# A change to a kernel

A Trainium2 kernel in Tile. Each change is traced through the code before it is run; then its result is given, and at the end why.

## The inputs

The reference program's inputs, by name, type and shape:

~~~text
x: float32 [4, 1024, 256]
ctx_1024: float32 [4, 77, 256]
_lenS2: int32 [4]
L0_attn_ln_w: float32 [256]
L0_attn_ln_b: float32 [256]
L0_attn_Wq: float32 [256, 256]
L0_attn_Wk: float32 [256, 256]
L0_attn_Wv: float32 [256, 512]
L0_attn_conv_q: float32 [256, 4]
L0_attn_conv_k: float32 [256, 4]
L0_attn_conv_v: float32 [512, 4]
L0_attn_Wb: float32 [256, 4]
L0_attn_Wa: float32 [256, 4]
L0_attn_A_log: float32 [4]
L0_attn_dt_bias: float32 [4]
L0_attn_Wg: float32 [256, 512]
L0_attn_norm_w: float32 [128]
L0_attn_Wo: float32 [512, 256]
L0_xattn_Wq: float32 [256, 1024]
L0_xattn_Wk: float32 [256, 1024]
L0_xattn_Wv: float32 [256, 1024]
L0_xattn_Wo: float32 [1024, 256]
L0_xattn_q_norm_w: float32 [64]
L0_xattn_k_norm_w: float32 [64]
L0_ffn_router_w: float32 [8, 256]
L0_ffn_gate_w: float32 [8, 256, 512]
L0_ffn_gate_b: float32 [8, 512]
L0_ffn_up_w: float32 [8, 256, 512]
L0_ffn_up_b: float32 [8, 512]
L0_ffn_down_w: float32 [8, 512, 256]
L0_ffn_down_b: float32 [8, 256]
~~~

## The kernel

This version passes the check below. Parts that the changes do not touch are left out, as marked.

~~~python
from contextlib import ExitStack, contextmanager
from itertools import chain, islice
import numpy as np
import concourse.bass as bass
import concourse.tile as tile
from concourse import mybir
from concourse._compat import with_exitstack
F32 = mybir.dt.float32
I32 = mybir.dt.int32
AF = mybir.ActivationFunctionType
ALU = mybir.AluOpType
AX = mybir.AxisListType
PSUM = bass.MemoryType.PSUM
P = 128
B, T, D = 4, 1024, 256
NS = T // P
KC = D // P
H, HK, HV = 4, 64, 128
DV = H * HV
NCH = (2 * D + DV) // P
NQK = 2 * D // P
KCONV = 4
HALO = KCONV - 1
XH, XD, SC = 16, 64, 77
XC = XH * XD // P
HH = XH // 2
HS = HH * SC
NV = (HS + P - 1) // P
NE, FF = 8, 512
FC = FF // P
EPS = 1e-5
Q = 32
NQ = P // Q
NT = (2 * B * T + NE * (P - 1)) // P
STRIDE = B * T + P
NROW = NE * STRIDE + NE * P
NF = 24
assert NF * P <= 2 * B * (NS - 2) * P - NE * (P - 1)
DX = D + 4
EW = 2 * KC * FF
EV = FC * D
B_G, B_U, B_D = 0, NE * FF, 2 * NE * FF
C_LNW, C_LNB = 0, KC
C_CONV = 2 * KC
C_XQ = C_CONV + NCH * KCONV
C_XK = C_XQ + 1
C_GB = C_XK + 1
C_UB = C_GB + NE * FC
NCOLS = C_UB + NE * FC
R_ALOG, R_DT, R_NW = 0, H, 2 * H
NROWS = 2 * H + HV
K_ID, K_LE, K_GT, K_NGE, K_ONE = range(5)
NSQ = 5
N_POS, N_PART, N_HEAD = 0, SC, SC + 1
N_ROWS = N_HEAD + 2
N_LT = N_ROWS + 2 * H * 4
N_NUM = N_LT + NE * NE
N_FREE = N_NUM + NE
N_STEP = N_FREE + NE
N_UNIT = N_STEP + max(NT, B * T // P)
NNARROW = N_UNIT + Q * Q // 2
def _consts():
    k = np.arange(P)[:, None]
    c = np.arange(P)[None, :]
    sq = np.zeros((NSQ, P, P), np.float32)
    sq[K_ID] = k == c
    sq[K_LE] = k <= c
    sq[K_GT] = k > c
    sq[K_NGE] = -1.0 * (c >= k)
    sq[K_ONE] = 1.0
    narrow = np.zeros((P, NNARROW), np.float32)
    narrow[:, N_POS : N_POS + SC] = np.arange(SC)
    narrow[:, N_PART] = np.arange(P)
    narrow[:, N_HEAD : N_HEAD + 2] = k // XD == np.arange(2)
    for r in range(2):
        for n in range(2):
            c0 = N_ROWS + (2 * r + n) * 2 * H + n * H + 2 * r
            narrow[:, c0 : c0 + 2] = k // XD == np.arange(2)
    e = np.arange(NE)
    narrow[:, N_LT : N_LT + NE * NE] = (e[None, :] < e[:, None]).reshape(-1)
    narrow[:, N_NUM : N_NUM + NE] = e
    narrow[:, N_FREE : N_FREE + NE] = e * STRIDE - 1
    narrow[:, N_STEP:N_UNIT] = np.arange(N_UNIT - N_STEP) * P
    unit = np.eye(Q, dtype=np.float32).reshape(Q // 2, 2, Q)
    narrow[: P // 2, N_UNIT:] = unit[:, 0].reshape(-1)
    narrow[P // 2 :, N_UNIT:] = unit[:, 1].reshape(-1)
    return np.ascontiguousarray(sq.transpose(1, 0, 2)), narrow
@with_exitstack
def kernel_body(ctx: ExitStack, tc: tile.TileContext, a: dict, out: bass.AP):
    nc = tc.nc
    mm = nc.tensor.matmul
    def bc(ap, shape):
        return ap.to_broadcast(shape)
    const = ctx.enter_context(tc.tile_pool(name="const", bufs=1))
    banks = ExitStack()
    ps_pool = [banks.enter_context(tc.tile_pool(name="ps", bufs=8, space=PSUM))]
    def bank(name, tag="bank", bufs=None):
        kw = {} if bufs is None else {"bufs": bufs}
        return ps_pool[0].tile([P, 512], F32, tag=tag, name=name, **kw)
    def new_banks(name, bufs, **kw):
        banks.close()
        ps_pool[0] = banks.enter_context(tc.tile_pool(name=name, bufs=bufs, space=PSUM, **kw))
    sq = const.tile([P, NSQ, P], F32, name="sq")
    nc.sync.dma_start(out=sq, in_=a["consts"])
    nw = const.tile([P, N_UNIT], F32, name="nw")
    nc.sync.dma_start(out=nw, in_=a["narrow"][:, 0:N_UNIT])
    cols = const.tile([P, NCOLS], F32, name="cols")
    nc.sync.dma_start(out=cols, in_=a["cols"])
    rows = const.tile([P, NROWS], F32, name="rows")
    nc.sync.dma_start(out=rows, in_=a["rows"])
    ident, le, gt, nge, ones = (sq[:, n, :] for n in (K_ID, K_LE, K_GT, K_NGE, K_ONE))
    rw = const.tile([P, KC, NE], F32, name="rw")
    nc.scalar.dma_start(out=rw, in_=a["rwT"].rearrange("(c p) e -> p c e", p=P))
    nhalf = const.tile([P, XH], F32, name="nhalf")
    nc.gpsimd.memset(nhalf, -0.5)
    phalf = const.tile([P, B], F32, name="phalf")
    nc.gpsimd.memset(phalf, 0.5)
    xg = tc.dram_tile([NROW, DX], F32, name="xg")
    bd = tc.dram_tile([2 * NE * FC, P], F32, name="bd")
    pbr = bank("pbr")
    nc.tensor.transpose(pbr[0 : 2 * NE * FC, 0:P], cols[:, C_GB:NCOLS], ident)
    br = const.tile([2 * NE * FC, P], F32, name="br")
    nc.vector.tensor_copy(br, pbr[0 : 2 * NE * FC, 0:P])
    nc.sync.dma_start(out=bd, in_=br)
    zero = const.tile([P, 1, DX], F32, name="zero")
    nc.gpsimd.memset(zero, 0.0)
    nc.vector.tensor_scalar_add(zero[:, 0, D : D + 1], nw[:, N_PART : N_PART + 1], float(NS * B * P))
    nc.scalar.dma_start(
        out=xg[NE * STRIDE :, :].rearrange("(r p) d -> p r d", p=P), in_=bc(zero, [P, NE, DX])
    )
    ab = tc.dram_tile([2 * NQ * B * H, Q * Q], F32, name="ab")
    ub = tc.dram_tile([2 * NQ * B * H, Q * Q], F32, name="ub")
    xd = tc.dram_tile([NS * B * P + P, D], F32, name="xd")
    nc.scalar.dma_start(out=xd[NS * B * P :, :], in_=zero[:, 0, 0:D])
    def tokens(i, src=None):
        if src is None:
            return xd[i * B * P : (i + 1) * B * P, :].rearrange("(b p) d -> p b d", b=B)
        return src[:, i * P : (i + 1) * P, :].rearrange("b p d -> p b d")
    def rsqrt(pool, src, n, eps, scale, name):
        r = pool.tile([P, n], F32, tag=name, name=name, bufs=4)
        nc.vector.tensor_scalar(r, src, scale, eps, ALU.mult, ALU.add)
        nc.gpsimd.tensor_tensor(r, r, nhalf[:, :n], ALU.pow)
        return r
    def layernorm(pool, dst, src, name):
        st = pool.tile([P, 6], F32, tag=f"st{name}", name=f"st{name}", bufs=4)
        mv = pool.tile([P, 2], F32, tag=f"mv{name}", name=f"mv{name}", bufs=4)
        nc.vector.bn_stats(st, src)
        nc.vector.bn_aggr(mv, st)
        r = rsqrt(pool, mv[:, 1:2], 1, EPS, 1.0, f"rs{name}")
        nc.vector.tensor_scalar(dst, src, mv[:, 0:1], r, ALU.subtract, ALU.mult)
    def scales(pool, mv, n, name):
        r, nm = (pool.tile([P, n], F32, tag=f"{t}{name}", name=t, bufs=4) for t in ("rs", "nm"))
        nc.vector.tensor_scalar_add(r, mv[:, :, 1], EPS)
        nc.gpsimd.tensor_tensor(r, r, nhalf[:, :n], ALU.pow)
        nc.vector.scalar_tensor_tensor(nm, mv[:, :, 0], -1.0, r, ALU.mult, ALU.mult)
        return r, nm
    alone = set()
    @contextmanager
    def in_order(*engines):
        traced = nc.cur_bb.bb.instructions
        last = traced[-1]
        yield
        first = next(k for k in reversed(range(len(traced))) if traced[k] is last) + 1
        info = mybir.DependencyInfo(mybir.DependencyClass.NoSync, mybir.DependencyReason.DATA)
        behind, fixed = {}, {}
        for ins in list(traced[first:]):
            e = ins.engine
            if e in engines:
                free = ins.name in alone
                for other in {d.get(e) for d in ((fixed,) if free else (behind, fixed))} - {None}:
                    tc.add_manual_dep(ins, other, info, reason="in order")
                behind[e] = ins.name
                if not free:
                    fixed[e] = ins.name
    def interleave(*gens):
        gens = list(gens)
        while gens:
            for g in list(gens):
                if next(g, gens) is gens:
                    gens.remove(g)
    scan_scope, proj_scope = ExitStack(), ExitStack()
    wp = scan_scope.enter_context(tc.tile_pool(name="dw", bufs=1))
    wk = scan_scope.enter_context(tc.tile_pool(name="dwk", bufs=2))
    slab = scan_scope.enter_context(tc.tile_pool(name="dslab", bufs=3))
    pj = proj_scope.enter_context(tc.tile_pool(name="pj", bufs=1, side="right"))
    wqkv = pj.tile([P, KC, NCH * P], F32, name="wqkv")
    wba = pj.tile([P, KC, 2 * H], F32, name="wba")
    off = 0
    for name, n in (("L0_attn_Wq", D), ("L0_attn_Wk", D), ("L0_attn_Wv", DV)):
        nc.scalar.dma_start(
            out=wqkv[:, :, off : off + n], in_=a[name].rearrange("(c p) n -> p c n", p=P)
        )
        off += n
    nc.scalar.dma_start(out=wba, in_=a["wba"].rearrange("(c p) n -> p c n", p=P))
    wg = wp.tile([P, KC, DV], F32, name="wg")
    nc.scalar.dma_start(out=wg, in_=a["L0_attn_Wg"].rearrange("(c p) n -> p c n", p=P))
    wo = wp.tile([P, H, D], F32, name="wo")
    nc.scalar.dma_start(out=wo, in_=a["L0_attn_Wo"].rearrange("(h p) n -> p h n", p=P))
    pnw = bank("pnw")
    nc.tensor.transpose(pnw[:, 0:P], rows[:, R_NW : R_NW + HV], ident)
    nwc = wp.tile([P, 1], F32, name="nwc")
    nc.vector.tensor_scalar_mul(nwc, pnw[:, 0:1], HV**0.5)
    nc.vector.tensor_scalar_mul(
        wo.rearrange("p h n -> p (h n)"), wo.rearrange("p h n -> p (h n)"), nwc
    )
    nega = pj.tile([P, H], F32, name="nega")
    nc.scalar.activation(nega, rows[:, R_ALOG : R_ALOG + H], AF.Exp)
    nc.vector.tensor_scalar(nega, nega, 1e30, -1.0, ALU.min, ALU.mult)
    state = []
    for b in range(B):
        s = wp.tile([P, 2, HV], F32, tag=f"state{b}", name=f"state{b}")
        nc.gpsimd.memset(s, 0.0)
        state.append(s)
    padded = []
    for j in range(4):
        z = wp.tile([P, H, P], F32, tag=f"pad{j}", name=f"pad{j}")
        nc.vector.memset(z, 0.0)
        padded.append(z)
    before = []
    def convolve(dst, c, nT):
        w0 = C_CONV + c * KCONV
        for j in range(2):
            pp = bank("pp")
            for kc in range(KC):
                mm(
                    pp[:, 0 : 2 * (HALO + P)],
                    lhsT=wqkv[:, kc, c * P : (c + 1) * P],
                    rhs=nT[:, kc, 2 * j : 2 * j + 2, :].rearrange("p b t -> p (b t)"),
                    start=kc == 0,
                    stop=kc == KC - 1,
                )
            yield
            pre = pp[:, 0 : 2 * (HALO + P)].rearrange("p (b t) -> p b t", b=2)
            ch = dst[:, 2 * j : 2 * j + 2, :]
            nc.scalar.activation(ch, pre[:, :, 0:P], AF.Identity, scale=cols[:, w0 : w0 + 1])
            for n in range(1, KCONV):
                nc.vector.scalar_tensor_tensor(
                    ch, pre[:, :, n : n + P], cols[:, w0 + n : w0 + n + 1], ch, ALU.mult, ALU.add
                )
        nc.scalar.activation(dst, dst, AF.Silu)
    def project(i, made):
        made["x"] = xi = slab.tile([P, B, D], F32, tag="xi", name="xi", bufs=3)
        nc.sync.dma_start(out=xi, in_=tokens(i, a["x"]))
        nT = slab.tile([P, KC, B, HALO + P], F32, tag="nT", name="nT")
        if i:
            nc.gpsimd.tensor_copy(nT[:, :, :, 0:HALO], before[-1][:, :, :, P:])
        else:
            nc.gpsimd.memset(nT[:, :, :, 0:HALO], 0.0)
        before.append(nT)
        mv = slab.tile([P, B, 2], F32, tag="mva", name="mva")
        for b in range(B):
            st = slab.tile([P, 6], F32, tag="sta", name="sta", bufs=4)
# ... lines 253 to 256 left out
        for b in range(B):
            n = pj.tile([P, D], F32, tag="nrm", name="nrm", bufs=4)
            nc.scalar.activation(
                n, xi[:, b, :], AF.Identity, scale=rs[:, b : b + 1], bias=nm[:, b : b + 1]
            )
            nrm.append(n)
        for c in range(KC):
            pt = bank("pt")
            for b in range(B):
                nc.tensor.transpose(
                    pt[:, b * P : (b + 1) * P], nrm[b][:, c * P : (c + 1) * P], ident
                )
            yield
            nc.scalar.activation(
                nT[:, c, :, HALO:],
                pt.rearrange("p (b t) -> p b t", b=B),
                AF.Identity,
                scale=cols[:, C_LNW + c : C_LNW + c + 1],
                bias=cols[:, C_LNB + c : C_LNB + c + 1],
            )
        pb = bank("pb")
        pba = pb[:, 0 : B * 2 * H].rearrange("p (b n) -> p b n", b=B)
        for b in range(B):
            for kc in range(KC):
                mm(
                    pba[:, b, :],
                    lhsT=nT[:, kc, b, HALO:],
                    rhs=wba[:, kc, :],
                    start=kc == 0,
                    stop=kc == KC - 1,
                )
        yield
        def small(name):
            return slab.tile([P, B, H], F32, tag=name, name=name)
        beta, za, u, s, s2, p, g = (small(n) for n in ("beta", "za", "u", "s", "s2", "p", "g"))
        nc.scalar.activation(beta, pba[:, :, 0:H], AF.Exp, scale=-1.0)
        nc.vector.tensor_tensor(
            za,
            pba[:, :, H : 2 * H],
            bc(rows[:, R_DT : R_DT + H].unsqueeze(1), [P, B, H]),
            ALU.add,
        )
        nc.vector.tensor_scalar_add(beta, beta, 1.0)
        nc.vector.reciprocal(beta, beta)
        nc.vector.scalar_tensor_tensor(u, za, -1.0, za, ALU.mult, ALU.max)
        nc.scalar.activation(u, u, AF.Exp, scale=-1.0)
        nc.vector.tensor_scalar_add(s, u, 2.0)
        nc.vector.reciprocal(s, s)
        nc.vector.tensor_tensor(s, s, u, ALU.mult)
        nc.vector.tensor_tensor(s2, s, s, ALU.mult)
        nc.vector.tensor_scalar_mul(p, s2, 1.0 / 17)
        for k in (15, 13, 11, 9, 7, 5, 3):
            nc.vector.scalar_tensor_tensor(p, p, 1.0 / k, s2, ALU.add, ALU.mult)
        nc.vector.scalar_tensor_tensor(p, p, 1.0, s, ALU.add, ALU.mult)
        nc.vector.tensor_scalar_max(za, za, 0.0)
        nc.vector.scalar_tensor_tensor(g, p, 2.0, za, ALU.mult, ALU.add)
        nc.vector.tensor_tensor(g, g, bc(nega.unsqueeze(1), [P, B, H]), ALU.mult)
        nc.vector.tensor_scalar_max(g, g, -1e30)
        kq = [slab.tile([P, 2, B, P], F32, tag=f"kq{r}", name="kq", bufs=3) for r in range(2)]
        pss = bank("pss")
        for r in range(2):
            for n in range(2):
                yield from convolve(kq[r][:, n], (1 - n) * 2 + r, nT)
                sqr = wk.tile([P, B, P], F32, tag="sqr", name="sqr", bufs=3)
                nc.scalar.activation(sqr, kq[r][:, n], AF.Square)
                yield
                o = N_ROWS + (2 * r + n) * 2 * H
                mm(
                    pss[0 : 2 * H, :],
                    lhsT=nw[:, o : o + 2 * H],
                    rhs=sqr.rearrange("p b t -> p (b t)"),
                    start=r == 0 and n == 0,
                    stop=r == 1 and n == 1,
                )
        yield
        ssT = wk.tile([P, B, P], F32, tag="sqr", name="ssT", bufs=3)
        nc.scalar.copy(ssT[0 : 2 * H].rearrange("p b t -> p (b t)"), pss[0 : 2 * H, :])
        pss = bank("psst")
        for b in range(B):
            nc.tensor.transpose(
                pss[:, b * 2 * H : (b + 1) * 2 * H], ssT[0 : 2 * H, b, :], ident[0 : 2 * H, 0 : 2 * H]
            )
        yield
        pd = bank("pd")
        for n, m in enumerate((le, gt, ones)):
            mm(
                pd[:, n * B * H : (n + 1) * B * H],
                lhsT=m,
                rhs=g.rearrange("p b h -> p (b h)"),
                start=True,
                stop=True,
            )
        yield
        ex = slab.tile([P, 3, B, H], F32, tag="ex", name="ex")
        nc.scalar.activation(ex.rearrange("p n b h -> p (n b h)"), pd[:, 0 : 3 * B * H], AF.Exp)
        el = slab.tile([P, B, 2], F32, tag="el", name="el")
        whole = ex[:, 2].rearrange("p b (r q) -> p b r q", q=2)
        for par in range(2):
            h0 = par * HK
            nc.vector.tensor_copy(el[h0 : h0 + HK], whole[h0 : h0 + HK, :, :, par])
        qw = slab.tile([P, B, 2, H], F32, tag="qw", name="qw")
        nc.vector.tensor_copy(qw[:, :, 0, :], ex[:, 0])
        nc.vector.tensor_scalar_mul(qw[:, :, 1, :], ex[:, 0], -1.0)
        eq, rk, ik, nb, cd = (small(n) for n in ("eq", "rk", "ik", "nb", "cd"))
        both = pss[:, 0 : 2 * B * H].rearrange("p (b n h) -> p n b h", n=2, b=B)
        nc.vector.tensor_scalar(eq, both[:, 1], 1e-6, EPS * HV * HK, ALU.add, ALU.mult)
        nc.vector.tensor_scalar_add(ik, both[:, 0], 1e-6)
        nc.vector.reciprocal(rk, ik)
        nc.gpsimd.tensor_tensor(ik, ik, bc(phalf.unsqueeze(2), [P, B, H]), ALU.pow)
        nc.vector.scalar_tensor_tensor(nb, beta, -1.0, rk, ALU.mult, ALU.mult)
        nc.vector.scalar_tensor_tensor(cd, ex[:, 1], -1.0, nb, ALU.mult, ALU.mult)
        made.update(nT=nT, kq=kq, g=g, nb=nb, cd=cd, ik=ik, eq=eq, el=el, qw=qw)
    def values(made):
        made["v"] = v = [slab.tile([P, B, P], F32, tag=f"v{c}", name="v", bufs=2) for c in range(H)]
        for c in range(H):
            yield from convolve(v[c], NQK + c, made["nT"])
    def work(name, shape, **kw):
        return wk.tile(shape, F32, tag=name, name=name, **kw)
    def prepare(i, b, made):
        g, kq = made["g"], made["kq"]
        ee = work("ee", [P, H, 2, P])
        nc.gpsimd.tensor_tensor(
            ee[:, :, 1, :], bc(le.unsqueeze(1), [P, H, P]), bc(g[:, b, :].unsqueeze(2), [P, H, P]), ALU.mult
        )
        yield
        pe = bank("pe")
        mm(pe, lhsT=gt, rhs=ee[:, :, 1, :], start=True, stop=True)
        nc.scalar.activation(ee[:, :, 0, :], pe.rearrange("p (h t) -> p h t", h=H), AF.Exp)
        nc.gpsimd.tensor_tensor(
            ee[:, :, 1, :], ee[:, :, 0, :], bc(nge.unsqueeze(1), [P, H, P]), ALU.mult
        )
        yield
        bp = made["bp"]
        pks = [bank("pk") for par in range(2)]
        for r in range(2):
            for par, pk in enumerate(pks):
                h0 = slice(par * HK, (par + 1) * HK)
                mm(
                    pk[:, r * 2 * P : (r + 1) * 2 * P],
                    lhsT=kq[r][h0, 0, b, :],
                    rhs=kq[r][h0, :, b, :],
                    start=True,
                    stop=True,
                )
        yield
        for par, pk in enumerate(pks):
            for r in range(2):
                h = 2 * r + par
                nc.vector.scalar_tensor_tensor(
                    bp[:, :, b * H + h],
                    pk[:, r * 2 * P : (r + 1) * 2 * P].rearrange("p (n t) -> p n t", n=2),
                    made["nb"][:, b, h : h + 1],
                    ee[:, h],
                    ALU.mult,
                    ALU.mult,
                )
    def blocks(i, made):
        n = NQ * B * H
        mine = slice((i % 2) * n, (i % 2 + 1) * n)
        def diagonal(x, j):
            return x[j * Q : (j + 1) * Q, :, j * Q : (j + 1) * Q]
        def kept(x, j):
            r0 = (i % 2) * n + j * B * H
            return x[r0 : r0 + B * H, :].rearrange("h (s t) -> s h t", s=Q)
        for j in range(NQ):
            nc.sync.dma_start(out=kept(ab, j), in_=diagonal(made["bp"][:, 0], j))
        am = slab.tile([P, Q, Q], F32, tag="am", name="am", bufs=1)
        for half in range(2):
            nc.sync.dma_start(
                out=am[half * n : (half + 1) * n].rearrange("p s t -> p (s t)"), in_=ab[mine, :]
            )
        ut = slab.tile([P, Q // 2, Q], F32, tag="ut", name="ut", bufs=1)
        pr = slab.tile([P, Q // 2, Q], F32, tag="pr", name="pr", bufs=1)
        nc.sync.dma_start(out=ut.rearrange("p r t -> p (r t)"), in_=a["narrow"][:, N_UNIT:])
        for k in range(Q - 1):
            r, w = k // 2 + 1, Q - 1 - k
            nc.vector.tensor_tensor(
                pr[:, :r, :w],
                bc(ut[:, :r, k : k + 1], [P, r, w]),
                bc(am[:, k : k + 1, k + 1 :], [P, r, w]),
                ALU.mult,
            )
            nc.vector.tensor_tensor(
                ut[:, :r, k + 1 :], ut[:, :r, k + 1 :], pr[:, :r, :w], ALU.add
            )
        for half in range(2):
            nc.sync.dma_start(
                out=ub[mine, :].rearrange("p (r q t) -> q p r t", q=2, t=Q)[half],
                in_=ut[half * n : (half + 1) * n],
            )
        for j in range(NQ):
            nc.sync.dma_start(out=diagonal(made["tt"], j), in_=kept(ub, j))
    def invert(b0, made):
        G = 2 * H
        bp, tt = made["bp"][:, 0, b0 * H : b0 * H + G], made["tt"][:, b0 * H : b0 * H + G]
        tr = work("tr", [P, G, P])
        for half in range(2):
            pw = bank("pw")
            for h in range(H):
                nc.tensor.transpose(pw[:, h * P : (h + 1) * P], tt[:, half * H + h, :], ident)
            (nc.scalar.copy if half else nc.vector.tensor_copy)(
                tr[:, half * H : (half + 1) * H].rearrange("p h t -> p (h t)"), pw
            )
        yield
        lo, hi = slice(0, Q), slice(Q, 2 * Q)
        early, late = (slice(0, Q), slice(2 * Q, 3 * Q)), (slice(Q, 2 * Q), slice(3 * Q, P))
        pl = bank("pl")
        for h in range(G):
            for e, l in zip(early, late):
                mm(
                    pl[l, h * Q : (h + 1) * Q],
                    lhsT=bp[e, h, l],
                    rhs=tr[e, h, e],
                    start=True,
                    stop=True,
                )
        yield
        p1 = work("wt", [P, G, HK])
        for n, l in enumerate(late):
            (nc.scalar.copy if n else nc.vector.tensor_copy)(
                p1[l, :, 0:Q], pl[l, 0 : G * Q].rearrange("p (h t) -> p h t", h=G)
            )
        pu = bank("pu")
        for h in range(G):
            for e, l in zip(early, late):
                mm(
                    pu[e, h * Q : (h + 1) * Q],
                    lhsT=p1[l, h, 0:Q],
                    rhs=tt[l, h, l],
                    start=True,
                    stop=True,
                )
            mm(pu[hi, h * Q : (h + 1) * Q], lhsT=tt[hi, h, hi], rhs=p1[hi, h, 0:Q], start=True, stop=True)
        yield
        pu3 = pu[:, 0 : G * Q].rearrange("p (h t) -> p h t", h=G)
        nc.vector.tensor_copy(tr[hi, :, lo], pu3[hi])
        for n, (e, l) in enumerate(zip(early, late)):
            (nc.vector.tensor_copy if n else nc.scalar.copy)(tt[e, :, l], pu3[e])
        e, l = slice(0, P // 2), slice(P // 2, P)
        pl = bank("pl")
        for h in range(G):
            mm(pl[l, h * HK : (h + 1) * HK], lhsT=bp[e, h, l], rhs=tr[e, h, e], start=True, stop=True)
        yield
        nc.scalar.copy(p1[l, :, 0:HK], pl[l, 0 : G * HK].rearrange("p (h t) -> p h t", h=G))
        pu = bank("pu")
        for h in range(G):
            mm(pu[e, h * HK : (h + 1) * HK], lhsT=p1[l, h, 0:HK], rhs=tt[l, h, l], start=True, stop=True)
        yield
        nc.vector.tensor_copy(tt[e, :, l], pu[e, 0 : G * HK].rearrange("p (h t) -> p h t", h=G))
    def scan(i, b, made):
# ... lines 507 to 560 left out
        py = bank("py")
# ... lines 562 to 609 left out
            nc.vector.scalar_tensor_tensor(
                u, u, made["el"][:, b, r : r + 1], pst[:, r * HV : (r + 1) * HV], ALU.mult, ALU.add
            )
        yield
        po3 = po.rearrange("p (h v) -> p h v", h=H)
        osq = work("sqr", [P, H, HV], bufs=3)
        nc.scalar.activation(osq, po3, AF.Square)
        so = slab.tile([P, H], F32, tag="so", name="so", bufs=4)
        nc.vector.tensor_reduce(so, osq, AX.X, ALU.add)
        nc.vector.tensor_tensor(so, so, made["eq"][:, b, :], ALU.add)
        nc.gpsimd.tensor_tensor(so, so, nhalf[:, :H], ALU.pow)
        yield
        pg = bank("pg")
        for kc in range(KC):
            mm(
                pg,
                lhsT=nT[:, kc, b, HALO:],
                rhs=wg[:, kc, :],
                start=kc == 0,
                stop=kc == KC - 1,
            )
        sg = work("sqr", [P, H, HV], bufs=3)
        nc.scalar.activation(sg, pg.rearrange("p (h v) -> p h v", h=H), AF.Silu)
        og = work("og", [P, H, HV])
        nc.vector.tensor_tensor(og, po3, bc(so.unsqueeze(2), [P, H, HV]), ALU.mult)
        nc.gpsimd.tensor_tensor(og, og, sg, ALU.mult)
        yield
        pot = bank("pot")
        for h in range(H):
            nc.tensor.transpose(pot[:, h * P : (h + 1) * P], og[:, h, :], ident)
        yield
        ot = work("qk", [P, H, P])
        nc.scalar.copy(ot.rearrange("p h t -> p (h t)"), pot)
        px = bank("px")
        for h in range(H):
            mm(px[:, 0:D], lhsT=ot[:, h, :], rhs=wo[:, h, :], start=h == 0, stop=h == H - 1)
        yield
        x1 = work("kd", [P, D])
        nc.vector.scalar_tensor_tensor(x1, made["x"][:, b, :], 2.0, px[:, 0:D], ALU.mult, ALU.add)
        st = slab.tile([P, 6], F32, tag="stb", name="stb", bufs=4)
        mv = slab.tile([P, 1, 2], F32, tag="mvb", name="mvb", bufs=4)
        nc.vector.bn_stats(st, x1)
        nc.vector.bn_aggr(mv[:, 0], st)
        rs, nm = scales(slab, mv, 1, "b")
        nc.scalar.activation(x1, x1, AF.Identity, scale=rs, bias=nm)
        nc.sync.dma_start(out=tokens(i)[:, b, :], in_=x1)
    made = [{} for _ in range(NS)]
    tts = []
    for j in range(2):
        tt = wp.tile([P, B * H, P], F32, tag=f"tt{j}", name=f"tt{j}")
        nc.gpsimd.memset(tt, 0.0)
        tts.append(tt)
    def prepared(i):
        made[i]["bp"] = slab.tile([P, 2, B * H, P], F32, tag="bp", name="bp", bufs=2)
        made[i]["tt"] = tts[i % 2]
        gens = [prepare(i, b, made[i]) for b in range(B)]
        interleave(*(chain(*gens[n::2]) for n in range(2)))
        blocks(i, made[i])
    def inverts(i):
        return [invert(b, made[i]) for b in range(0, B, 2)]
    def scans(i):
        return [
            chain(scan(i, b, made[i]), scan(i, b + 1, made[i])) for b in range(0, B, 2)
        ]
    interleave(project(0, made[0]))
    prepared(0)
    interleave(values(made[0]), project(1, made[1]))
    interleave(*inverts(0))
    for i in range(NS - 1):
        prepared(i + 1)
        ahead = project(i + 2, made[i + 2]) if i + 2 < NS else iter(())
        interleave(*scans(i), chain(values(made[i + 1]), islice(ahead, 9)))
        interleave(*inverts(i + 1), ahead)
    proj_scope.close()
    w_scope = ExitStack()
    xkv = w_scope.enter_context(tc.tile_pool(name="xkv", bufs=1, side="right"))
    xwk = xkv.tile([P, KC, XH * XD], F32, name="xwk")
    def xload(w, n):
        nc.sync.dma_start(out=w, in_=a[f"L0_xattn_{n}"].rearrange("(c p) n -> p c n", p=P))
    xload(xwk, "Wk")
    interleave(*scans(NS - 1))
    scan_scope.close()
    new_banks("xps", 2)
    lk = ctx.enter_context(tc.tile_pool(name="lk", bufs=1))
    wdn = lk.tile([P, NE * EV], F32, name="wdn")
    ball = lk.tile([P, B_D + NE * D], F32, name="ball")
    c0 = KC * XH * XD
    c1 = c0 + XC * B * 2 * SC
    xwq = wdn[:, 0:c0].rearrange("p (c n) -> p c n", c=KC)
    kbd = wdn[:, c0:c1].rearrange("p (b c s) -> p b c s", b=B, s=2 * SC)
    vo = ball.rearrange("p (b c n) -> p b c n", b=B, n=D)
    x_scope, xk_scope = ExitStack(), ExitStack()
    sp = x_scope.enter_context(tc.tile_pool(name="sp", bufs=1))
    rp = x_scope.enter_context(tc.tile_pool(name="rp", bufs=1))
    tp = x_scope.enter_context(tc.tile_pool(name="tp", bufs=1))
    xk = xk_scope.enter_context(tc.tile_pool(name="xk", bufs=1))
    cp = w_scope.enter_context(tc.tile_pool(name="cp", bufs=2, side="right"))
    xwv = cp.tile([P, KC, XH * XD], F32, name="xwv", bufs=1)
    xwo = cp.tile([P, XC, D], F32, name="xwo", bufs=1)
    cx = cp.tile([SC, B, D], F32, name="cx", bufs=1)
    nc.sync.dma_start(out=cx, in_=a["ctx_1024"].rearrange("b s d -> s b d"))
    leni = xk.tile([P, B], I32, name="leni")
    nc.sync.dma_start(out=leni, in_=a["lens"])
    xload(xwv, "Wv")
    xload(xwo, "Wo")
    xload(xwq, "Wq")
    def slab_in(pool, i):
        xs = pool.tile([P, B, DX], F32, tag="xs", name="xs", bufs=4)
        nc.sync.dma_start(out=xs[:, :, 0:D], in_=tokens(i))
        return xs
    slabs = [slab_in(sp, i) for i in range(4)]
    nc.gpsimd.memset(kbd, 0.0)
    lens = xk.tile([P, B], F32, name="lens")
    nc.vector.tensor_copy(lens, leni)
    alive = xk.tile([SC, B], F32, name="alive")
    nc.vector.tensor_scalar(alive, lens[:SC], nw[:SC, N_PART : N_PART + 1], None, ALU.is_gt)
    bias = xk.tile([P, B, SC], F32, name="bias")
    for b in range(B):
        nc.vector.tensor_scalar(
            bias[:, b, :], nw[:, N_POS : N_POS + SC], lens[:, b : b + 1], -1e30, ALU.is_ge, ALU.mult
        )
    wqk = xk.tile([P, 1], F32, name="wqk")
    nc.vector.tensor_tensor(wqk, cols[:, C_XQ : C_XQ + 1], cols[:, C_XK : C_XK + 1], ALU.mult)
    cT = cp.tile([P, KC, B * SC], F32, name="cT", bufs=1)
    for c in range(KC):
        pt = bank("pc", "pt")
        for b in range(B):
            nc.tensor.transpose(
                pt[:, b * SC : (b + 1) * SC], cx[:, b, c * P : (c + 1) * P], ident[:SC, :SC]
            )
        nc.vector.tensor_copy(cT[:, c, :], pt[:, 0 : B * SC])
    def keys(b):
        for j in range(2):
# ... lines 743 to 753 left out
            ksq = cp.tile([SC, HH, XD], F32, tag="ksq", name="ksq")
            nc.scalar.activation(ksq, pk3, AF.Square)
            ks = cp.tile([SC, HH], F32, tag="ks", name="ks")
            nc.vector.tensor_reduce(ks, ksq, AX.X, ALU.add)
            kr = cp.tile([SC, HH], F32, tag="kr", name="kr")
# ... lines 759 to 761 left out
            kn = cp.tile([SC, HH, XD], F32, tag="kn", name="kn")
# ... lines 763 to 779 left out
    NP = HH // 2
    wide = NV * P + 2 * SC
    vz = [cp.tile([P, NP * wide], F32, name=f"vz{n}", bufs=1) for n in range(2)]
    nc.gpsimd.memset(vz[0], 0.0)
    nc.vector.memset(vz[1], 0.0)
    def projected():
        for half in range(2):
            vT = cp.tile([P, NP, B * SC], F32, tag="vT", name="vT", bufs=1)
# ... lines 788 to 800 left out
            for b in range(B):
# ... lines 802 to 811 left out
                for c in range(NV):
# ... lines 813 to 827 left out
                    else:
                        nc.vector.tensor_copy(dst, po[:, 0:D])
    interleave(*(keys(b) for b in range(B)), projected())
    w_scope.close()
    ek = ctx.enter_context(tc.tile_pool(name="ek", bufs=1, side="right"))
    wall = ek.tile([P, NE * EW], F32, name="wall")
# ... lines 834 to 839 left out
    xp = xk_scope.enter_context(tc.tile_pool(name="xp", bufs=2))
    xq_scope = ExitStack()
    xq = xq_scope.enter_context(tc.tile_pool(name="xq", bufs=2, side="right"))
    units = [{"i": i, "b": b, "half": half} for i in range(NS) for b in range(B) for half in range(2)]
    LAST = HS - (NV - 1) * P
    def tokens_turned(t):
        if t["half"] == 0:
            x = slabs[t["i"]][:, t["b"], 0:D]
            pt = bank("pxt", "pt")
            for c in range(KC):
                nc.tensor.transpose(pt[:, c * P : (c + 1) * P], x[:, c * P : (c + 1) * P], ident)
            xT = xq.tile([P, KC, P], F32, tag="xT", name="xT")
            nc.scalar.copy(xT.rearrange("p c t -> p (c t)"), pt[:, 0 : KC * P])
            t["xT"] = t["next"]["xT"] = xT
    def queries(t):
# ... lines 855 to 864 left out
        t["qs"] = qs = xq.tile([P, HH * XD], F32, tag="qs", name="qs")
        nc.scalar.copy(qs, pq)
        t["qsq"] = qsq = xq.tile([P, HH, XD], F32, tag="qsq", name="qsq")
        nc.scalar.activation(qsq, pq.rearrange("p (h d) -> p h d", d=XD), AF.Square)
    def norms(t):
        t["rq"] = rq = xp.tile([P, HH], F32, tag="rq", name="rq", bufs=4)
        nc.vector.tensor_reduce(rq, t["qsq"], AX.X, ALU.add)
        nc.vector.tensor_scalar_add(rq, rq, XD * EPS)
        nc.gpsimd.tensor_tensor(rq, rq, nhalf[:, :HH], ALU.pow)
    def turned_queries(t):
        pt = bank("pqt", "pt")
        for c in range(HH // 2):
            nc.tensor.transpose(
                pt[:, c * P : (c + 1) * P],
                t["qs"][:, c * P : (c + 1) * P],
                ident,
            )
        t["qT"] = qT = xq.tile([P, HH // 2, P], F32, tag="qT", name="qT")
        nc.scalar.copy(qT.rearrange("p c t -> p (c t)"), pt)
    def scores(t):
        b, half, qT = t["b"], t["half"], t["qT"]
        t["sc"] = sc = xp.tile([P, HH, SC], F32, tag="sc", name="sc", bufs=5)
        for g in range(2):
            ps = bank("psc", "psc", 2)
            for c in range(2):
                mm(
                    ps[:, c * 2 * SC : (c + 1) * 2 * SC],
                    lhsT=qT[:, 2 * g + c, :],
                    rhs=kbd[:, b, half * XC // 2 + 2 * g + c, :],
# ... lines 894 to 896 left out
            nc.vector.tensor_tensor(
                sc[:, 4 * g : 4 * g + 4, :],
                ps[:, 0 : 4 * SC].rearrange("p (h s) -> p h s", s=SC),
                bc(bias[:, b : b + 1, :], [P, 4, SC]),
                ALU.add,
            )
        t["ntop"] = ntop = xp.tile([P, HH], F32, tag="ntop", name="ntop", bufs=3)
        nc.vector.tensor_reduce(ntop, sc, AX.X, ALU.max, negate=True)
        nc.vector.tensor_tensor(ntop, ntop, t["rq"], ALU.mult)
    def exponentials(t):
        sc = t["sc"]
        for h in range(HH):
            nc.scalar.activation(
                sc[:, h], sc[:, h], AF.Exp, scale=t["rq"][:, h : h + 1], bias=t["ntop"][:, h : h + 1]
            )
    def shares(t):
        sc = t["sc"]
        den = xp.tile([P, HH], F32, tag="den", name="den", bufs=3)
        nc.vector.tensor_reduce(den, sc, AX.X, ALU.add)
        nc.vector.reciprocal(den, den)
        nc.gpsimd.tensor_tensor(sc, sc, bc(den.unsqueeze(2), [P, HH, SC]), ALU.mult)
    def turned_weights(t):
        sc = t["sc"].rearrange("p h s -> p (h s)")
        t["aT"] = aT = xp.tile([P, NV, P], F32, tag="aT", name="aT")
        for c0, c1 in ((0, NV - 1), (NV - 1, NV)):
            pt = bank("pat", "pat", 2)
            for c in range(c0, c1):
                w = P if c < NV - 1 else LAST
                nc.tensor.transpose(pt[:w, (c - c0) * P : (c - c0 + 1) * P], sc[:, c * P : c * P + w], ident)
            w = P if c0 == 0 else LAST
            nc.scalar.copy(
                aT[:w, c0:c1, :].rearrange("p c t -> p (c t)"), pt[:w, 0 : (c1 - c0) * P]
            )
    def outputs(t):
# ... lines 931 to 934 left out
        for c in range(NV):
            w = P if c < NV - 1 else LAST
            mm(
                px[:, 0:D],
                lhsT=aT[:w, c, :],
                rhs=vo[:w, b, half * NV + c, :],
                start=half == 0 and c == 0,
                stop=half == 1 and c == NV - 1,
            )
    def added(t):
        if t["half"] == 1:
            x = slabs[t["i"]][:, t["b"], 0:D]
            nc.vector.tensor_tensor(x, x, t["px"][:, 0:D], ALU.add)
            st = xp.tile([P, 6], F32, tag="stc", name="stc")
            t["mv"] = mv = xp.tile([P, 2], F32, tag="mvc", name="mvc")
            nc.vector.bn_stats(st, x)
            nc.vector.bn_aggr(mv, st)
            t["rs"] = rsqrt(xp, mv[:, 1:2], 1, EPS, 1.0, "rsc")
    def normed(t):
        if t["half"] == 1:
            x = slabs[t["i"]][:, t["b"], 0:D]
            nc.vector.tensor_scalar(x, x, t["mv"][:, 0:1], t["rs"], ALU.subtract, ALU.mult)
    slots = ek.tile([P, NS, B, 2], I32, name="slots")
    free = ek.tile([P, NE], F32, name="free")
    nc.vector.tensor_copy(free, nw[:, N_FREE : N_FREE + NE])
    ahead = ek.tile([P, B + 1, NE], F32, name="ahead")
    nc.vector.memset(ahead, 0.0)
    spare = ["pt"]
    def route(i):
        xs = slabs[i]
        nc.sync.dma_start(out=tokens(i), in_=xs[:, :, 0:D])
        xT = rp.tile([P, KC, B * P], F32, tag="xT", name="xT3")
# ... lines 967 to 985 left out
        pw = rp.tile([P, B, NE], F32, tag="pw", name="pw")
        red = rp.tile([P, B], F32, tag="red", name="red")
        def over(x):
            return bc(x.unsqueeze(2), [P, B, NE])
# ... lines 990 to 996 left out
        big, same = (rp.tile([P, B, NE, NE], F32, tag=n, name=n) for n in ("big", "same"))
        pj_, pe_ = bc(pw.unsqueeze(2), [P, B, NE, NE]), bc(pw.unsqueeze(3), [P, B, NE, NE])
        lt = nw[:, N_LT : N_LT + NE * NE].rearrange("p (o e j) -> p o e j", o=1, e=NE)
        nc.vector.tensor_tensor(big, pj_, pe_, ALU.is_gt)
        nc.vector.tensor_tensor(same, pj_, pe_, ALU.is_equal)
# ... lines 1002 to 1004 left out
        rank = rp.tile([P, B, NE], F32, tag="rank", name="rank")
        nc.vector.tensor_reduce(rank, big, AX.X, ALU.add)
        sel = rp.tile([P, 3, B, NE], F32, tag="sel", name="sel")
# ... lines 1008 to 1010 left out
        for b in range(B):
            nc.vector.tensor_tensor(ahead[:, b + 1], ahead[:, b], sel[:, 2, b, :], ALU.add)
        yield
        pc = bank("pcount", spare[0])
        n = B * NE
        mm(pc[:, 0 : n + NE], lhsT=ones, rhs=ahead.rearrange("p b e -> p (b e)"), start=True, stop=False)
        mm(pc[:, 0:n], lhsT=le, rhs=sel[:, 2].rearrange("p b e -> p (b e)"), start=False, stop=True)
        got = rp.tile([P, B, 2, NE], F32, tag="got", name="got")
        pair = sel[:, 0:2].rearrange("p k b e -> p b k e")
        nc.vector.tensor_tensor(got, pair, bc(pw.unsqueeze(2), [P, B, 2, NE]), ALU.mult)
        share = rp.tile([P, B, 2], F32, tag="share", name="share")
        nc.vector.tensor_reduce(share, got, AX.X, ALU.add)
# ... lines 1023 to 1026 left out
        nc.vector.tensor_scalar(
            xs[:, :, D], nw[:, N_STEP : N_STEP + B], nw[:, N_PART : N_PART + 1], float(i * B * P), ALU.add, ALU.add
        )
        first = rp.tile([P, B, NE], F32, tag="first", name="first")
        number = nw[:, N_NUM : N_NUM + NE].unsqueeze(1)
        nc.vector.tensor_tensor(first, sel[:, 0], bc(number, [P, B, NE]), ALU.mult)
        nc.vector.tensor_reduce(xs[:, :, D + 1], first, AX.X, ALU.add)
        yield
        place = rp.tile([P, B, NE], F32, tag="place", name="place")
# ... lines 1036 to 1041 left out
        nc.vector.tensor_tensor(free, free, pc[:, n : n + NE], ALU.add)
        nc.vector.tensor_tensor(got, pair, bc(place.unsqueeze(2), [P, B, 2, NE]), ALU.mult)
        at = rp.tile([P, B, 2], F32, tag="at", name="at")
        nc.vector.tensor_reduce(at, got, AX.X, ALU.add)
# ... lines 1046 to 1057 left out
        if i + 4 < NS:
            slabs.append(slab_in(sp, i + 4))
    def apart(ins, group):
        ins = getattr(ins, "ins", ins)
        tc.declare_no_dep(ins, group=group, reason="rows of its own")
        tc.add_to_no_dep_group(group, ins)
    tabs = []
    def table(name, upto, n, w, row0):
        steps = nw[:, N_STEP : N_STEP + n]
        past = tp.tile([P, n, NE], F32, name=f"past{name}")
        nc.vector.scalar_tensor_tensor(
# ... lines 1069 to 1075 left out
        ex_, row = ek.tile([P, n], F32, name=f"tex{name}"), tp.tile([P, n], F32, name=f"trow{name}")
# ... lines 1077 to 1083 left out
        ei, ri = (ek.tile([P, n], I32, name=f"{t}{name}") for t in ("ei", "ri"))
        nc.vector.tensor_copy(ei, ex_)
        nc.vector.tensor_copy(ri, row)
        tabs.append((ei, ri, ex_))
        yield
    def small8(name):
        return tp.tile([P, NE], F32, name=name)
    def whole_tiles(name, dst, op, j0, n):
        count, full = small8(f"count{name}"), tp.tile([P, NE, n], F32, name=f"full{name}")
        nc.vector.tensor_tensor(count, free, nw[:, N_FREE : N_FREE + NE], ALU.subtract)
        nc.vector.tensor_tensor(
            full,
            bc(count.unsqueeze(2), [P, NE, n]),
            bc(nw[:, N_STEP + j0 : N_STEP + j0 + n].unsqueeze(1), [P, NE, n]),
            op,
        )
        nc.vector.tensor_reduce(dst, full, AX.X, ALU.add)
    def summed(upto, nt):
        sq8 = tp.tile([P, NE, NE], F32, tag="sq8", name="sq8")
        lt = nw[:, N_LT : N_LT + NE * NE].rearrange("p (e j) -> p e j", e=NE)
        nc.vector.tensor_tensor(sq8, bc(nt.unsqueeze(1), [P, NE, NE]), lt, ALU.mult)
        nc.vector.tensor_reduce(upto, sq8, AX.X, ALU.add)
        nc.vector.tensor_tensor(upto, upto, nt, ALU.add)
    upa, na, more = (ek.tile([P, NE], F32, name=n) for n in ("upa", "na", "more"))
    def first_table():
# ... lines 1109 to 1118 left out
        nc.vector.tensor_tensor(more[:, : NE - 1], more[:, : NE - 1], na[:, 1:], ALU.add)
        yield from table("a", upa, NF, w, 0.0)
    def last_table():
        nt, w, upb = small8("ntb"), small8("wb"), small8("upb")
        whole_tiles("b", nt, ALU.is_gt, 0, T * B // P)
        yield
        nc.vector.tensor_tensor(nt, nt, na, ALU.subtract)
        summed(upb, nt)
        yield
        nc.vector.tensor_tensor(w, more, nt, ALU.subtract)
        nc.vector.tensor_scalar(w, w, 1.0 * P, float(STRIDE), ALU.mult, ALU.add)
        row0 = small8("row0")
        nc.vector.tensor_scalar_mul(row0[:, 0:1], na[:, 0:1], 1.0 * P)
        yield from table("b", upb, NT - NF, w, row0[:, 0:1])
    def down_weights(e):
        nc.sync.dma_start(
            out=wdn[:, e * EV : (e + 1) * EV].rearrange("p (c n) -> p c n", n=D),
            in_=a["L0_ffn_down_w"][e].rearrange("(c p) n -> p c n", p=P),
        )
    def biases(b):
        n0, n1 = b * 2 * NV * D, (b + 1) * 2 * NV * D
        m = min(n1, B_D)
        nc.sync.dma_start(
            out=ball[:, n0:m].rearrange("p (n c) -> p n c", c=P),
            in_=bc(bd[n0 // P : m // P, :].rearrange("(o n) c -> o n c", o=1), [P, (m - n0) // P, P]),
        )
        if m < n1:
            nc.sync.dma_start(
                out=ball[:, B_D:],
                in_=bc(a["L0_ffn_down_b"].rearrange("(o e) d -> o (e d)", o=1), [P, NE * D]),
            )
    def follow(n):
        last = N - 2 * B
        if n == N - 1 - 6:
            for e in (*range(c0 // EV), NE - 1):
                down_weights(e)
        for b in range(B):
            if n + 4 == last + 2 * b + 1:
                for e in range(c0 // EV, NE - 1):
                    if c0 + b * XC * 2 * SC < min((e + 1) * EV, c1) <= c0 + (b + 1) * XC * 2 * SC:
                        down_weights(e)
            if n == last + 2 * b + 1:
                biases(b)
    SP, PE, DVE, ACT, POOL = (
# ... lines 1163 to 1165 left out
    def fetch(j):
        t = st[j]
        tab = tabs[j >= NF]
        k = j - (j >= NF) * NF
        t["table"] = [x[:, k : k + 1] for x in tab]
        t["row"] = nc.values_load(
            t["table"][1][0:1], engines=(SP,), min_val=0, max_val=NROW - P,
            skip_runtime_bounds_check_because="a row of its table",
        )
        t["x"] = mp.tile([P, DX], F32, tag="mx", name="mx", bufs=8)
        nc.sync.dma_start(out=t["x"], in_=xg[bass.ds(t["row"], P), :])
    def turned(j):
        t = st[j]
        pt = bank("pmx", spare[0])
        for c in range(KC):
            nc.tensor.transpose(pt[:, c * P : (c + 1) * P], t["x"][:, c * P : (c + 1) * P], ident)
        t["xT"] = mp.tile([P, KC, P], F32, tag="mxT", name="mxT", bufs=4)
        nc.scalar.copy(t["xT"].rearrange("p c n -> p (c n)"), pt[:, 0 : KC * P])
    N, routing = len(units), iter(())
    for t, behind in zip(units, units[1:]):
        t["next"] = behind
    parts = (
        (shares, 2), (added, -1), (scores, 4), (exponentials, 3), (turned_weights, 1), (norms, 5), (normed, -1),
# ... lines 1189 to 1191 left out
    with in_order(PE, DVE, ACT, POOL, SP):
        for n in range(-7, N + 1):
# ... lines 1194 to 1199 left out
            if n == N - 4:
                for _ in listing:
                    pass
                xq_scope.close()
                mp = ctx.enter_context(tc.tile_pool(name="mp", bufs=1, side="right"))
# ... lines 1205 to 1209 left out
            m = n - 1
            if m >= 0 and m % (2 * B) == 2 * B - 1:
                for _ in routing:
                    pass
                routing = route(m // (2 * B))
                if m // (2 * B) == NS - 2:
# ... lines 1216 to 1219 left out
    ep = ctx.enter_context(tc.tile_pool(name="ep", bufs=2, side="right"))
    def zero_rows():
        behind = ek.tile([P, NE], I32, name="behind")
        nc.vector.tensor_scalar_add(behind, free, 1.0)
        for e in range(NE):
            row = nc.values_load(
                behind[0:1, e : e + 1], engines=(SP,), min_val=0, max_val=NROW - P,
                skip_runtime_bounds_check_because="within the expert's rows and the tile behind them",
            )
            apart(nc.sync.dma_start(out=xg[bass.ds(row, P), :], in_=zero[:, 0, :]), "scatter")
            yield
    def hidden(j):
# ... lines 1232 to 1236 left out
        pg, pu = bank("pgt"), bank("pup")
        for ps, off in ((pg, 0), (pu, KC * FF)):
            for c in range(KC):
                mm(
                    ps,
                    lhsT=t["xT"][:, c, :],
                    rhs=wall[:, bass.ds(e * EW + off + c * FF, FF)],
# ... lines 1244 to 1246 left out
        sg = ep.tile([P, FF], F32, tag="sg", name="sge", bufs=2)
# ... lines 1248 to 1250 left out
        t["h"] = ep.tile([P, FF], F32, tag="mh", name="mh", bufs=2)
        nc.vector.tensor_tensor(t["h"], pu, sg, ALU.mult)
    def turn_h(j):
        t = st[j]
        pt = bank("pmh")
        for f in range(FC):
            nc.tensor.transpose(pt[:, f * P : (f + 1) * P], t["h"][:, f * P : (f + 1) * P], ident)
        t["hT"] = ep.tile([P, FC, P], F32, tag="mhT", name="mhT", bufs=3)
        nc.scalar.copy(t["hT"].rearrange("p c n -> p (c n)"), pt)
    def down(j):
# ... lines 1261 to 1271 left out
        e0, w = t["x"][:, D + 1 : D + 2], ep.tile([P, 2], F32, tag="mw", name="mw", bufs=6)
# ... lines 1273 to 1280 left out
        row = ep.tile([P, 1], I32, tag="mrow", name="mrow", bufs=6)
        nc.vector.tensor_copy(row, t["x"][:, D : D + 1])
        y = ep.tile([P, D], F32, tag="my", name="my", bufs=4)
# ... lines 1284 to 1291 left out
        )
    routing = chain(routing, zero_rows(), last_table())
    with in_order(DVE):
        for j in range(NT + 3):
# ... lines 1296 to 1298 left out
            for _ in range(2):
                next(routing, None)
    assert len(tabs) == 2
    x_scope.close()
    lp = ctx.enter_context(tc.tile_pool(name="lp", bufs=1))
    eps = ek.tile([P, 1], F32, name="eps")
    nc.vector.memset(eps, EPS)
    sums = [lp.tile([P, B, D], F32, tag="xs", name="xs", bufs=NS) for i in range(NS)]
    for i in range(NS):
        (nc.scalar if i % 2 else nc.sync).dma_start(out=sums[i], in_=tokens(i))
    def combine(i):
        xs = sums[i]
        mv = ep.tile([P, B, 2], F32, tag="mv", name="mv")
        for b in range(B):
            x = xs[:, b, :]
            st = ep.tile([P, 6], F32, tag="st", name="st", bufs=4)
            nc.vector.bn_stats(st, x)
            nc.vector.bn_aggr(mv[:, b], st)
        r, nm = (ep.tile([P, B], F32, tag=n, name=n) for n in ("r", "nm"))
# ... lines 1318 to 1330 left out
    for i in range(NS):
        combine(i)
    banks.close()
_WHOLE = [
    "x",
# ... lines 1336 to 1350 left out
def _laid_out(inputs):
    g = {k: np.asarray(v) for k, v in inputs.items()}
    def columns(v, n):
        return np.asarray(v).reshape(n, P).T
    conv = np.concatenate([g[f"L0_attn_conv_{n}"] for n in "qkv"], axis=0)
    cols = np.concatenate(
        [
# ... lines 1358 to 1360 left out
            np.tile(g["L0_xattn_q_norm_w"], P // XD).reshape(P, 1),
            np.tile(g["L0_xattn_k_norm_w"], P // XD).reshape(P, 1),
# ... lines 1363 to 1370 left out
    arrays["rows"] = np.tile(row[None, :], (P, 1))
    arrays["lens"] = np.tile(g["_lenS2"][None, :], (P, 1))
# ... lines 1373 to 1376 left out
def kernel(**inputs):
    import concourse.bacc as _bacc
    from concourse.bass_utils import run_bass_kernel_spmd as _run
    nc = _bacc.Bacc("TRN2", target_bir_lowering=False, num_devices=1)
    arrays = _laid_out(inputs)
    args = {
        k[3:]: nc.dram_tensor(k, v.shape, mybir.dt.from_np(v.dtype), kind="ExternalInput").ap()
        for k, v in arrays.items()
    }
    out = nc.dram_tensor("out_0", (B, T, D), F32, kind="ExternalOutput").ap()
# ... lines 1387 to 1391 left out
~~~

## The check

Each version is built for the chip and then run in the instruction-level simulator with its race detector on. The run must end, and the outputs must be finite and agree with the reference within bounds. A version can fail by a data race, a semaphore race, a deadlock, NaN or inf, wrong values, a read of memory that it has not written, or a refusal by the build. The simulator fills memory that was never written with NaN and refuses most reads of bytes that still belong to an earlier tile. Tile gives a tile its slot at its first write; tiles of one tag take their slots in the order in which the code first writes them, while other ready work may be reordered; a deadlock over slots is found when the kernel is built. The race detector takes semaphore waits and drains, with what follows from them, as order. Queue order serves between TensorE's matmuls and transposes, except in the row-tile case below; on another engine it does not order a compute instruction's write after an earlier compute instruction's read, whatever the distance. It also counts as data races, when nothing orders them, two engines on one PSUM bank and 32-partition quadrant, reads included; two matmuls from different row tiles of one tiling mode into one bank and quadrant; and two Pool instructions in which different Q7 cores both read or both write the same 16 partitions, the cores being counted from each operand's start partition. A wait on an engine's compute instruction covers its earlier compute instructions. Most reads of SBUF or PSUM bytes last written under another tensor's name are refused, padding included.

## Change 1, to the kernel above

~~~diff
--- before.py
+++ after.py
@@ -93,7 +93,7 @@
         return ap.to_broadcast(shape)
     const = ctx.enter_context(tc.tile_pool(name="const", bufs=1))
     banks = ExitStack()
-    ps_pool = [banks.enter_context(tc.tile_pool(name="ps", bufs=8, space=PSUM))]
+    ps_pool = [banks.enter_context(tc.tile_pool(name="ps", bufs=7, space=PSUM))]
     def bank(name, tag="bank", bufs=None):
         kw = {} if bufs is None else {"bufs": bufs}
         return ps_pool[0].tile([P, 512], F32, tag=tag, name=name, **kw)
@@ -313,25 +313,31 @@
         nc.vector.tensor_tensor(g, g, bc(nega.unsqueeze(1), [P, B, H]), ALU.mult)
         nc.vector.tensor_scalar_max(g, g, -1e30)
         kq = [slab.tile([P, 2, B, P], F32, tag=f"kq{r}", name="kq", bufs=3) for r in range(2)]
-        pss = bank("pss")
+        pss = bank("pss", "pss", 1)
+        sqrs = []
+        def lengths(k):
+            o = N_ROWS + k * 2 * H
+            mm(
+                pss[0 : 2 * H, :],
+                lhsT=nw[:, o : o + 2 * H],
+                rhs=sqrs[k].rearrange("p b t -> p (b t)"),
+                start=k == 0,
+                stop=k == 3,
+            )
         for r in range(2):
             for n in range(2):
                 yield from convolve(kq[r][:, n], (1 - n) * 2 + r, nT)
                 sqr = wk.tile([P, B, P], F32, tag="sqr", name="sqr", bufs=3)
                 nc.scalar.activation(sqr, kq[r][:, n], AF.Square)
+                sqrs.append(sqr)
+                if len(sqrs) > 1:
+                    lengths(len(sqrs) - 2)
                 yield
-                o = N_ROWS + (2 * r + n) * 2 * H
-                mm(
-                    pss[0 : 2 * H, :],
-                    lhsT=nw[:, o : o + 2 * H],
-                    rhs=sqr.rearrange("p b t -> p (b t)"),
-                    start=r == 0 and n == 0,
-                    stop=r == 1 and n == 1,
-                )
+        lengths(3)
         yield
         ssT = wk.tile([P, B, P], F32, tag="sqr", name="ssT", bufs=3)
         nc.scalar.copy(ssT[0 : 2 * H].rearrange("p b t -> p (b t)"), pss[0 : 2 * H, :])
-        pss = bank("psst")
+        pss = bank("psst", "pss", 1)
         for b in range(B):
             nc.tensor.transpose(
                 pss[:, b * 2 * H : (b + 1) * 2 * H], ssT[0 : 2 * H, b, :], ident[0 : 2 * H, 0 : 2 * H]
@@ -663,7 +669,9 @@
         made[i]["bp"] = slab.tile([P, 2, B * H, P], F32, tag="bp", name="bp", bufs=2)
         made[i]["tt"] = tts[i % 2]
         gens = [prepare(i, b, made[i]) for b in range(B)]
-        interleave(*(chain(*gens[n::2]) for n in range(2)))
+        for pair in (gens[0:2], gens[2:4]):
+            for _ in zip(*pair):
+                yield
         blocks(i, made[i])
     def inverts(i):
         return [invert(b, made[i]) for b in range(0, B, 2)]
@@ -671,15 +679,19 @@
         return [
             chain(scan(i, b, made[i]), scan(i, b + 1, made[i])) for b in range(0, B, 2)
         ]
+    SOME, MOST = 9, 15
     interleave(project(0, made[0]))
-    prepared(0)
-    interleave(values(made[0]), project(1, made[1]))
+    interleave(prepared(0))
+    ahead = project(1, made[1])
+    interleave(values(made[0]), islice(ahead, MOST))
     interleave(*inverts(0))
     for i in range(NS - 1):
-        prepared(i + 1)
+        behind = ahead
         ahead = project(i + 2, made[i + 2]) if i + 2 < NS else iter(())
-        interleave(*scans(i), chain(values(made[i + 1]), islice(ahead, 9)))
-        interleave(*inverts(i + 1), ahead)
+        interleave(
+            *scans(i), chain(behind, prepared(i + 1), values(made[i + 1]), islice(ahead, SOME))
+        )
+        interleave(*inverts(i + 1), islice(ahead, MOST - SOME))
     proj_scope.close()
     w_scope = ExitStack()
     xkv = w_scope.enter_context(tc.tile_pool(name="xkv", bufs=1, side="right"))
~~~

### Trace

1. The diff, hunk by hunk.
- Hunk 1: the default `bufs` of pool `ps` goes from 8 to 7, so tag `bank` has seven banks.
- Hunk 2: `pss` and `psst` move to a new tag `pss` with one bank. The length matmuls move into `lengths(k)`, issued one convolution later, with `lengths(3)` after the loop. Columns are `N_ROWS + k*2*H`, tile `sqrs[k]`.
- Hunk 3: `prepared` becomes a generator that runs pairs (0,1) and (2,3) of `prepare` with `for _ in zip(*pair)`, then `blocks`.
- Hunk 4: `project(1)` is cut after `MOST` = 15 yields and its rest goes into the next trip as `behind`. `prepared(i + 1)` joins `values` in the chain beside `scans(i)`. `project(i + 2)` is taken for 9 and then 6 yields.

2. PSUM space. Tag `bank` takes 7 × 2 KiB and tag `pss` takes 1 × 2 KiB, which makes 16 KiB per partition. That is exactly the eight banks the Trainium skill (PSUM page) gives. `new_banks` closes the pool before `xps` opens. Space closes.

3. Do the delayed matmuls keep their operands? `k` runs 0, 1, 2, 3 as `2*r + n` did, so `o` is the same. `start=k == 0` and `stop=k == 3` mark the first and last of one group. `pss` now sits in a bank no other group uses while it is open, so no other `start` clears its written-bits. The four matmuls are all TensorE writes to the same rows 0 to 7, with K = 128. `nw` holds these columns, since `N_ROWS` lies below `N_UNIT`. Operands close.

4. Could the one `pss` bank block? `pss` is first written by `lengths(0)`, and its last reader is `nc.scalar.copy(ssT[0 : 2 * H]...)`. `psst` is first written by transposes that need `ssT`, so they already follow that copy. `psst` is last read by `eq` and `ik` at the end of the same `project`. The next `project` comes after `behind` in the chain. No cycle is visible.

5. Could tag `sqr`, with 3 slots, block? The printed yields of `project` are 2 for `pt`, 1 for `pb`, 4 × (2 + 1) for the loop, then 3, which makes 18; lines 253 to 256 are left out. On that count 9 yields stop after k = 1, with `lengths(1)` still untraced. If scans were to trace `osq`, `sg` and another `osq` before it, the third could want the slot of `sqrs[1]`. `lengths(1)` needs only `sqrs[1]`, `nw` and `lengths(0)`, none of which waits for the scan. No `in_order` covers this part, so the matmul is ready work and can be placed earlier. The same holds for `lengths(3)` at the 15-yield cut. No cycle follows from the printed lines.

6. Are dictionary entries present when read? `chain(behind, prepared(i + 1), values(made[i + 1]), ...)` runs lazily. `behind` ends with `made.update(nT=nT, kq=kq, g=g, ...)` before `prepare` reads `made["g"]`. `prepared(0)` follows the full `project(0)`. `values` reads `nT` after the update. In the last trip, i = 6, `ahead` is `iter(())` and `behind` is the rest of `project(7)`. Names close.

7. Does `prepared` run every `prepare` to its end? `prepare` has three yields: after `ee[:, :, 1, :]` from `le` and `g`; after the `nge` product; and after the `pk` matmuls. The last segment, after the third yield, holds the only writes of `bp`: `nc.vector.scalar_tensor_tensor(bp[:, :, b * H + h], ...)`.
- Trip 1 of `zip` for pair (0,1): both generators reach yield 1.
- Trips 2 and 3: both reach yields 2 and 3. For b = 1, both `pk` banks have been written.
- Trip 4: `zip` calls `next` on b = 0. It runs the last segment, writes `bp[:, :, 0:4]` and raises StopIteration. `zip` ends at once and never calls `next` on b = 1.

The removed `interleave` kept every generator until `next(g, gens) is gens`, so it drained both. Here b = 1 never gets its last segment.

8. Pair (2,3) goes the same way: b = 2 writes `bp[:, :, 8:12]`, and b = 3 never writes `bp[:, :, 12:16]`. So columns 4 to 7 and 12 to 15 of the `B * H` = 16 axis stay unwritten in `bp`, in both n planes. Does another line write them? `blocks` only reads `made["bp"][:, 0]`, `invert` only reads `bp`, and `bp` is a fresh tile from `slab` with no memset. Any such write in the left-out lines of `scan` would in any case be traced after `blocks`.

9. First reader. `blocks(0, made[0])` runs as soon as both pairs end, inside `interleave(prepared(0))`. Its first loop issues `nc.sync.dma_start(out=kept(ab, j), in_=diagonal(made["bp"][:, 0], j))`. For j = 0 that reads partitions 0 to 31, all 16 head columns and 32 elements each. Eight of the 16 columns were never written. This is the tag's first slot, `slab` is open from the start on the left, and no earlier pool on that side has been closed. The bytes are thus unwritten memory, which the simulator holds as NaN. All four j read such bytes.

10. Would it spread if the read were let through? `ab` goes into `am`, the products into `ut`, then `ub`, `tt` and the scan state. NaN would then travel into outputs, so that would be a consequence of the same read. It does not depend on the schedule, because the missing writes are never traced.

11. The rest, briefly. The abandoned `pk` banks have TensorE writers and no reader, so their release waits only on those writes, and seven slots suffice. `bp` with two slots is used for i and i + 1, and `tts` has two tiles in step with it. `kq` has three slots for i, i + 1 and i + 2. `nT` has two slots, and `nT(i + 2)` waits for the readers of `nT(i)` in `scan(i)`, whose `pg` matmuls do not need `nT(i + 2)`. The inner lines of `scan` are left out.

12. Weighing. The space, the operands, the one-bank tag and the lazy names close on the printed lines. The `zip` loop leaves half of `bp` unwritten in every slab, and the DMAs of `blocks(0)` should meet it first on every schedule. The forecast is a read of never-written memory. NaN on the way is the nearest other description of the same fault.

Verdict before the run: it reads memory that it has not written, or goes out of bounds (chance of passing: 3 in 100).

### Result

The version read memory that it had not written, or went out of bounds.

~~~text
RuntimeError: Attempt to read data for sbuf tensor bp_328 (id: 66) accessed memory that's partially uninitialized
~~~

## Trying a fix

Steps 7 to 9 found it: `bp_328` in the message is a `bp` tile, partially uninitialized because `zip(*pair)` drops the odd `prepare` before its last segment. A repair must drain both generators before `blocks`; `interleave(*pair)` does so without changing the yields of `prepared`.

~~~diff
--- before.py
+++ after.py
@@ -673,4 +673,5 @@
             for _ in zip(*pair):
                 yield
+            interleave(*pair)
         blocks(i, made[i])
     def inverts(i):
~~~

When `zip` stops, the even generator is spent and the odd one has one segment left; `interleave` runs it, so all 16 columns of `bp` are written before `blocks`. The odd `pk` banks gain DVE readers, so their release now waits on those. These readers need no later bank, so seven slots likely suffice. The remaining risk is a slot deadlock or race in the left-out lines of `scan`. Chance of passing: 85 in 100.

The patched version passed the check.

The pass confirms that running the odd generators to their end removes the failure; the patched version was not run on a chip, and no run tested hunks 1, 2 or 4 alone. The patch cures the fault: the missing writes are traced, and neither an overlap nor a part of the change is given up. The remark on `scan` rested on left-out lines.

## Why change 1 failed

The deciding rule is Python's: `zip` stops at the first generator that ends and does not ask the later ones. Before the change `interleave` protected these lines, since it drops a generator only once it has ended.

By the code, a chip would be harmed too: the matrices of b = 1 and b = 3 are never computed, and leftover SBUF bytes would be used in their place. This was not run on a chip.

The trace in hindsight. The forecast was right. Step 7 decided it, by counting three yields and running the fourth `zip` trip; steps 8 and 9 took it to the unwritten columns and their first reader.

Step 11 is false in "`nT` has two slots, and `nT(i + 2)` waits for the readers of `nT(i)`". `slab` has `bufs=3` and `nT` gives none of its own, so it has three slots, and `nT(i + 3)` is the one that reuses the slot of `nT(i)`.

Step 5 rests partly on the left-out lines 253 to 256, as it says, and on ready work being placed earlier. The patched version keeps the seven banks, the single `pss` bank, the delayed `lengths` and the 9 and 15 cuts, so the doubts of steps 2 to 5 close for the check.

To carry over. When a loop that drains generators is replaced by `zip`, run the trip on which the first one ends and list what each of the others still had to do from the `yield` where it stands.
